# A change to a kernel

A Trainium2 kernel in raw Bass. Each change is traced through the code before it is run; then its result is given, and at the end why.

## The inputs

From the reference program:

~~~python
kernel_name = 'mk_adj_preln_d2_adj_r2_7d0e90'
~~~

The reference program's inputs, by name, type and shape:

~~~text
x: float32 [16, 512, 128]
adj: float32 [512, 512]
L0_gnn_alpha_train: float32 [512]
L0_gnn_w: float32 [128, 128]
L0_gnn_d: float32 [128]
L0_gnn_fc_in_w: float32 [128, 128]
L0_gnn_fc_in_b: float32 [128]
L1_gnn_Wc: float32 [128, 128]
L1_gnn_bc: float32 [128]
L1_gnn_g1: float32 [128]
L1_gnn_be1: float32 [128]
L1_gnn_Wq: float32 [128, 128]
L1_gnn_Wk: float32 [128, 128]
L1_gnn_Wv: float32 [128, 128]
L1_gnn_Wo: float32 [128, 128]
L1_gnn_bo: float32 [128]
L1_gnn_g2: float32 [128]
L1_gnn_be2: float32 [128]
L1_gnn_W1: float32 [128, 256]
L1_gnn_b1: float32 [256]
L1_gnn_W2: float32 [256, 128]
L1_gnn_b2: float32 [128]
L1_gnn_g3: float32 [128]
L1_gnn_be3: float32 [128]
~~~

## The kernel

This version passes the check below. Parts that the changes do not touch are left out, as marked.

~~~python
from contextlib import ExitStack
from math import comb
import concourse.bass as bass
from concourse import mybir
F32 = mybir.dt.float32
F32R = mybir.dt.float32r
BF16 = mybir.dt.bfloat16
ALU = mybir.AluOpType
ACT = mybir.ActivationFunctionType
AX = mybir.AxisListType
BATCH, N, D = 16, 512, 128
P = 128
NT = N // P
STEPS = 8
DT = 1.0 / STEPS
HEADS = 4
HD = D // HEADS
HID = 2 * D
HT = HID // P
EPS = 1e-5
GROUP = 3
MASKED = 1e30
TINY = 1e-15
UNITS = NT * HEADS
assert (STEPS + 1) == GROUP * GROUP and BATCH % 2 == 0
def at_least(eng, semaphore, value):
    if isinstance(value, int) and value <= 0:
        return
    eng.wait_ge(semaphore, value)
def rounds(eng, body, first_full, after_full, last):
    for r in range(first_full):
        body(r, r % 2, r // 2)
    with eng.Fori(first_full // 2, after_full // 2) as half:
        body(2 * half, 0, half)
        body(2 * half + 1, 1, half)
    for r in range(after_full, last):
        body(r, r % 2, r // 2)
def within(r, low, high):
    return low <= r <= high if isinstance(r, int) else True
class Shared:
    pass
def two_layers(nc, x, adj, alpha, w, d, fc_w, fc_b, Wc, bc, g1, be1, Wq, Wk, Wv, Wo, bo, g2, be2, W1, b1, W2, b2,
# ... lines 43 to 45 left out
    with ExitStack() as whole:
        def tensor(ctx, name, shape, dt=F32):
            return ctx.enter_context(nc.sbuf_tensor(name, shape, dt))
        def sem(name):
            return whole.enter_context(nc.semaphore(name))
        psum = [whole.enter_context(nc.psum_tensor(f"bank{i}", [P, N], F32)) for i in range(8)]
        waited = (sem("dve_waited"), sem("pool_waited"))
# ... lines 53 to 70 left out
        one.stats = tensor(whole, "stats_a", [P, NT, 6])
        one.mv = tensor(whole, "mv_a", [P, NT, 2])
# ... lines 73 to 84 left out
        one.stats_ready = sem("a_stats")
        one.mv_ready = sem("a_mv")
# ... lines 87 to 93 left out
def y_moments(dve, one, y, b, dve_waited):
    at_least(dve, one.mv_ready, b)
    for t in range(NT):
        last = dve.bn_stats(one.stats[:, t, :], y[:, bass.ds(b * N + t * D, D)])
    last.then_inc(one.stats_ready, 1)
    dve.wait_ge(one.stats_ready, b + 1)
    at_least(dve, one.scales, 2 * b)
    dve.sem_inc(dve_waited, 1)
    for t in range(NT):
        last = dve.bn_aggr(one.mv[:, t, :], one.stats[:, t, :])
    last.then_inc(one.mv_ready, 1)
def inverse_root(pool, b, mv, mv_ready, var_eps, rstd, pool_step, used_sem, used, exponent, pool_waited):
    pool.wait_ge(mv_ready, b + 1)
    at_least(pool, pool_step, 2 * b)
    at_least(pool, used_sem, used)
    pool.sem_inc(pool_waited, 1)
    pool.tensor_scalar(var_eps[:, :], mv[:, :, 1], EPS, None, ALU.add).then_inc(pool_step, 1)
    pool.wait_ge(pool_step, 2 * b + 1)
    pool.tensor_tensor(out=rstd[:, :], in0=var_eps[:, :], in1=exponent[:, :], op=ALU.pow).then_inc(pool_step, 1)
def h_scales(pool, one, b, s, exponent, pool_waited):
    inverse_root(pool, b, one.mv, one.mv_ready, one.var_eps, one.rstd[s], one.pool_step, one.h_ready, NT * (b - 1),
                 exponent, pool_waited)
    pool.wait_ge(one.pool_step, 2 * b + 2)
    pool.tensor_tensor(out=one.mean_rstd[:, :], in0=one.mv[:, :, 0], in1=one.rstd[s][:, :],
                       op=ALU.mult).then_inc(one.scales, 1)
    pool.wait_ge(one.scales, 2 * b + 1)
    pool.tensor_tensor(out=one.shift[s][:, :], in0=one.mean_rstd[:, :], in1=one.minus_one[:, :],
                       op=ALU.mult).then_inc(one.scales, 1)
def normalise(act, one, y, b, s, t, used_sem):
    if t == 0:
        act.wait_ge(one.scales, 2 * b + 2)
        at_least(act, used_sem, b - 1)
    act.activation(one.h[s][:, t, :], y[:, bass.ds(b * N + t * D, D)], ACT.Relu,
                   scale=one.rstd[s][:, t:t + 1], bias=one.shift[s][:, t:t + 1]).then_inc(one.h_ready, 1)
def layer0(nc, whole, tensor, sem, psum, x_dram, adj, alpha, w, d, fc_w, fc_b, rows, weights, mlp, one,
           y, adjT, mask, ident, ones, exponent, two_over_lam, waited):
    dve_waited, pool_waited = waited
    with ExitStack() as ctx:
        def sb(name, shape, dt=F32):
            return tensor(ctx, name, shape, dt)
# ... lines 134 to 136 left out
        fc_in = sb("fc_in", [P, D])
        b_in = sb("b_in", [P, 1])
        P3T = sb("P3T", [P, NT, N])
# ... lines 140 to 149 left out
        W = powers[:, 1, 0:D]
        B = sb("B", [P, GROUP, GROUP, D])
        B_parts = [sb(f"B_{part}", [P, GROUP, GROUP, D], F32R) for part in ("hi", "lo")]
        U = sb("U", [P, NT, STEPS + 1])
# ... lines 154 to 157 left out
        S = sb("S", [P, NT, N])
# ... lines 159 to 174 left out
        x_in = [sb(f"x_in{i}", [P, NT, D]) for i in range(2)]
        stats = sb("stats", [P, NT, 6])
        mv = [sb(f"mv{i}", [P, NT, 2]) for i in range(2)]
# ... lines 178 to 191 left out
        PT_parts, P2T_parts = (PT_hi, PT_lo), (P2T_hi, P2T_lo)
        loaded = sem("adj_loaded")
        small_loaded = sem("small_loaded")
        x_loaded = [sem(f"x_loaded{i}") for i in range(2)]
# ... lines 196 to 199 left out
        P_ready = sem("P_ready")
        PT_psum = sem("PT_psum")
        PT_ready = sem("PT_ready")
# ... lines 203 to 209 left out
        FW_psum = sem("FW_psum")
        B_step = sem("B_step")
        P2_psum = sem("P2_psum")
        P2_ready = sem("P2_ready")
        P3_psum = sem("P3_psum")
        P3_ready = sem("P3_ready")
        U_psum = sem("U_psum")
        U_ready = sem("U_ready")
# ... lines 218 to 222 left out
        S_ready = sem("S_ready")
# ... lines 224 to 235 left out
        stats_ready = sem("stats_ready")
        mv_ready = sem("mv_ready")
        ln_pool = sem("ln_pool")
# ... lines 239 to 243 left out
        PT_hi_ready, PT_lo_ready, B_hi_ready, B_lo_ready = (
            sem(n) for n in ("PT_hi_ready", "PT_lo_ready", "B_hi_ready", "B_lo_ready"))
        C_psum = sem("C_psum")
        C2_ready = sem("C2_ready")
        Y1_psum = sem("Y1_psum")
        Y1_ready = sem("Y1_ready")
        Y0_psum = sem("Y0_psum")
        y_ready = sem("y_ready")
        SQ_BANK = psum[7]
        def products(left, right):
            (left_hi, left_lo), (right_hi, right_lo) = left, right
            return (left_hi, right_hi), (left_hi, right_lo), (left_lo, right_hi)
        ident_tiles = ident[:, :].unsqueeze(1).broadcast_to([P, NT, D])
        n_B = sum(STEPS - j for j in range(STEPS))
        def diagonal_of(tile):
            a = tile[:, :, 0:D]
            step = list(map(list, a.ap))
            step[1][0] += D
            return bass.AP(tensor=a.tensor, offset=a.offset, ap=step)
        with nc.Block() as block:
            @block.sync
            def _(sp):
# ... lines 266 to 270 left out
                sp.dma_start(w_in[:, :], w).then_inc(small_loaded, 16)
                sp.dma_start(fc_in[:, :], fc_w).then_inc(small_loaded, 16)
                sp.dma_start(d_in[:, :], d.rearrange("(p o) -> p o", o=1)).then_inc(small_loaded, 16)
                sp.dma_start(b_in[:, :], fc_b.rearrange("(p o) -> p o", o=1)).then_inc(small_loaded, 16)
                def load_layer1_weights():
                    for n, row in enumerate(rows):
                        sp.dma_start(one.row_in[:, n, :], row.rearrange("(o d) -> o d", o=1)
                                     ).then_inc(one.rows_loaded, 16)
                    for tile, source in zip((one.Wcs, one.Wqs, one.Wks, one.Wvs, one.Wos), weights):
                        sp.dma_start(tile[:, :], source).then_inc(one.weights_loaded, 16)
                    W1, W2, b1 = mlp
                    sp.dma_start(one.W1s[:, :], W1).then_inc(one.mlp_loaded, 16)
                    sp.dma_start(one.W2s[:, :, :], W2.rearrange("(j p) d -> p j d", p=P)).then_inc(one.mlp_loaded, 16)
                    sp.dma_start(one.b1s[:, :], b1.rearrange("(j p) -> p j", p=P),
                                 allow_slow_non_contiguous=True).then_inc(one.mlp_loaded, 16)
                def load_x(b, s, half):
                    at_least(sp, x0_ready, b - 1)
                    at_least(sp, x_bias_ready, b - 1)
                    sp.dma_start(x_in[s][:, :, :], x_dram[:, bass.ds(b, 1), :, :].rearrange("p b t d -> p (b t) d")
                                 ).then_inc(x_loaded[s], 16)
                    if isinstance(b, int) and b == 1:
                        load_layer1_weights()
                rounds(sp, load_x, 2, BATCH, BATCH)
            @block.gpsimd
            def _(pool):
# ... lines 296 to 302 left out
                def scales(b, s):
# ... lines 304 to 314 left out
                    pool.wait_ge(ln_pool, 4 * b + 3)
                    pool.sem_inc(pool_waited, 1)
                    pool.tensor_scalar(shift_ln[s][:, :], mean_rstd[s][:, :], -1.0, None,
                                       ALU.mult).then_inc(ln_pool, 1)
                def round_(r, s, half):
                    if within(r, 0, BATCH - 2):
                        scales(r + 1, 1 - s)
                    b = r
                    pool.wait_ge(bias_ready, 1)
                    at_least(pool, y_ready, NT * (b - 1))
                    pool.tensor_tensor(out=x_bias[s][:, :, :], in0=x_in[s][:, :, :], in1=bias[:, :, :],
                                       op=ALU.add).then_inc(x_bias_ready, 1)
                scales(0, 0)
                rounds(pool, round_, 2, BATCH - 2, BATCH)
# ... lines 329 to 332 left out
            def _(pe):
# ... lines 334 to 343 left out
                pe.matmul(psum[5][:, 0:D], wT[:, :], dwT[:, :], start=True, stop=True).then_inc(weff_psum, 1)
                pe.wait_ge(P_ready, 2 * NT)
                for mt in range(NT):
                    pe.wait_ge(adjT_ready, mt + 1)
# ... lines 348 to 351 left out
                for k in range(1, STEPS + 1):
                    pe.wait_ge(power_ready, k)
                    pe.matmul(psum[5][:, 0:D + 1], W, powers[:, k - 1, :], start=True,
                              stop=True).then_inc(power_psum, 1)
                pe.wait_ge(PT_ready, NT)
                for mt in range(NT):
                    for k in range(NT):
                        last = pe.matmul(psum[mt][:, :], Pn[:, k, mt * P:(mt + 1) * P], PT[:, k, :],
                                         start=k == 0, stop=k == NT - 1)
                    last.then_inc(P2_psum, 1)
                pe.wait_ge(S_ready, 2)
                pe.matmul(SQ_BANK[:, 0:1], ones[:, :], row_sum[:, :], start=True, stop=True).then_inc(sum_psum, 1)
                pe.wait_ge(power_ready, STEPS + 1)
                for k in range(STEPS + 1):
                    last = pe.matmul(psum[4 + k // NT][:, k % NT * D:(k % NT + 1) * D], fc_in[:, :],
                                     powers[:, k, 0:D], start=True, stop=True)
                last.then_inc(FW_psum, 1)
                pe.wait_ge(P2_ready, NT)
                for mt in range(NT):
                    for k in range(NT):
                        last = pe.matmul(psum[mt][:, :], Pn[:, k, mt * P:(mt + 1) * P], P2T[:, k, :],
                                         start=k == 0, stop=k == NT - 1)
                    last.then_inc(P3_psum, 1)
                pe.wait_ge(P3_ready, NT)
                def U_columns(g):
                    pe.wait_ge(U_ready, g + 1)
                    for nt in range(NT):
                        if g == 0:
                            for j, op in enumerate((PT, P2T, P3T)):
                                for k in range(NT):
                                    last = pe.matmul(psum[0][:, 4 * nt + j:4 * nt + j + 1],
                                                     op[:, k, nt * P:(nt + 1) * P], U[:, k, 0:1],
                                                     start=k == 0, stop=k == NT - 1)
                        else:
                            n_cols = 3 if g == 1 else 2
                            for k in range(NT):
                                last = pe.matmul(psum[0][:, 4 * nt:4 * nt + n_cols],
                                                 P3T[:, k, nt * P:(nt + 1) * P],
                                                 U[:, k, 3 * g - 2:3 * g - 2 + n_cols],
                                                 start=k == 0, stop=k == NT - 1)
                    last.then_inc(U_psum, 1)
                def bias_rows():
                    pe.wait_ge(U_ready, GROUP + 1)
                    pe.wait_ge(beta_ready, STEPS + 1)
                    for nt in range(NT):
                        pe.transpose(psum[1][0:STEPS + 1, nt * P:(nt + 1) * P], U[:, nt, :], ident[:, :])
                    pe.transpose(psum[2][0:STEPS + 1, 0:D], beta[:, :], ident[:, :]).then_inc(rows_psum, 1)
                def bias_part():
                    pe.wait_ge(rows_ready, 2)
                    for nt in range(NT):
                        last = pe.matmul(psum[3][:, nt * D:(nt + 1) * D], U_rows[:, nt * P:(nt + 1) * P],
                                         beta_rows[:, :], start=True, stop=True)
                    last.then_inc(bias_psum, 1)
                U_columns(0)
                pe.wait_ge(B_step, STEPS + 1 + n_B)
                def square(r, s, mt):
                    if mt == 0:
                        pe.wait_ge(trace_step, 3 * r + 1)
                    else:
                        pe.wait_ge(square_ready, NT * r + mt)
                    for k in range(NT):
                        last = pe.matmul(SQ_BANK[:, :], Sq[s][:, k, mt * P:(mt + 1) * P], Sq[s][:, k, :],
                                         start=k == 0, stop=k == NT - 1)
                    last.then_inc(square_psum, 1)
                def node_product(bank, s, power_parts):
                    for k in range(NT):
                        for n, (x, p) in enumerate(products(x0_parts[s], power_parts)):
                            last = pe.matmul(bank[:, :], x[:, k, :], p[:, k, :], start=k == 0 and n == 0,
                                             stop=k == NT - 1 and n == 2)
                    return last
                def eigenvalue():
# ... lines 423 to 435 left out
                    pe.matmul(psum[4][:, NT:NT + 2], ones[:, :], quotient[:, :], start=True,
                              stop=True).then_inc(quotient_psum, 1)
                def round_(r, s, half):
                    enters, leaves, squares = within(r, 0, BATCH - 1), within(r, 1, BATCH), within(r, 0, BATCH - 1)
                    if isinstance(r, int) and r == 1:
# ... lines 441 to 460 left out
                    if enters:
# ... lines 462 to 468 left out
                        at_least(pe, T_lo_ready[1], r)
                        node_product(psum[5], s, PT_parts).then_inc(T_psum[1], 1)
                    first = isinstance(r, int) and r == 0
                    if first:
# ... lines 473 to 489 left out
                    if enters:
                        at_least(pe, T_lo_ready[2], r)
                        node_product(psum[6], s, P2T_parts).then_inc(T_psum[2], 1)
                    if squares:
                        square(r, s, 2)
# ... lines 495 to 507 left out
            def _(act):
                act.wait_ge(small_loaded, 16 * 5)
                act.activation(a_exp[:, :], alpha_in[:, :], ACT.Exp, scale=-1.0).then_inc(alpha_exp, 1)
                for mt in range(NT):
                    act.wait_ge(adjT_psum, mt + 1)
                    act.activation(adjT[:, mt, :], psum[mt][:, :], ACT.Copy).then_inc(adjT_ready, 1)
                for mt in range(NT):
                    act.wait_ge(PT_psum, mt + 1)
                    act.activation(PT[:, mt, :], psum[mt][:, :], ACT.Copy).then_inc(PT_ready, 1)
                for mt in range(NT):
                    act.wait_ge(P2_psum, mt + 1)
                    act.activation(P2T[:, mt, :], psum[mt][:, :], ACT.Copy).then_inc(P2_ready, 1)
                act.wait_ge(PT_ready, NT)
                act.wait_ge(S_ready, 3)
                act.activation(PT_parts[0][:, :, :], PT[:, :, :], ACT.Copy).then_inc(PT_hi_ready, 1)
                for mt in range(NT):
                    act.wait_ge(P3_psum, mt + 1)
                    act.activation(P3T[:, mt, :], psum[mt][:, :], ACT.Copy).then_inc(P3_ready, 1)
                act.wait_ge(P2_ready, NT)
                act.activation(P2T_parts[0][:, :, :], P2T[:, :, :], ACT.Copy).then_inc(PT_hi_ready, 1)
                def enter(b, s):
                    act.wait_ge(ln_pool, 4 * b + 4)
                    at_least(act, T_psum[2], b - 1)
                    at_least(act, x0_lo_ready, b - 1)
                    for t in range(NT):
                        last = act.activation(x0[s][:, t, :], x_in[s][:, t, :], ACT.Relu,
                                              scale=rstd[s][:, t:t + 1], bias=shift_ln[s][:, t:t + 1])
                    last.then_inc(x0_ready, 1)
                    act.wait_ge(x0_ready, b + 1)
                    act.activation(x0_parts[s][0][:, :, :], x0[s][:, :, :], ACT.Copy).then_inc(x0_hi_ready, 1)
                def T_hi(m, b, s):
                    act.wait_ge(T_psum[m], b + 1)
                    act.activation(T_parts[s][m][0][:, :], psum[4 + m][:, :], ACT.Copy).then_inc(T_hi_ready[m], 1)
                def square_out(r, s, mt):
                    act.wait_ge(square_psum, NT * r + mt + 1)
                    if mt == 0:
                        act.wait_ge(trace_step, 3 * r + 3)
                    act.activation(Sq[1 - s][:, mt, :], SQ_BANK[:, :], ACT.Copy,
                                   scale=trace_inv2[:, 0:1]).then_inc(square_ready, 1)
                def round_(r, s, half):
                    enters, leaves, squares = within(r, 0, BATCH - 1), within(r, 1, BATCH), within(r, 0, BATCH - 1)
                    if leaves:
                        for nt in range(NT):
                            act.wait_ge(C_psum, NT * (r - 1) + nt + 1)
                            act.activation(C2[:, nt, :], psum[nt][:, 2 * D:3 * D], ACT.Copy).then_inc(C2_ready, 1)
                    if enters:
                        T_hi(0, r, s)
# ... lines 555 to 557 left out
                    if leaves:
                        for nt in range(NT):
                            act.wait_ge(Y1_psum, NT * (r - 1) + nt + 1)
                            act.activation(Y1[:, nt, :], psum[nt][:, D:2 * D], ACT.Copy).then_inc(Y1_ready, 1)
                    if squares:
                        square_out(r, s, 1)
                    if within(r, 0, BATCH - 2):
                        enter(r + 1, 1 - s)
                    if enters:
                        T_hi(2, r, s)
                    if squares:
                        square_out(r, s, 2)
                        square_out(r, s, 3)
                enter(0, 0)
                act.wait_ge(B_step, STEPS + 1 + n_B)
                act.activation(B_parts[0][:, :, :, :], B[:, :, :, :], ACT.Copy).then_inc(B_hi_ready, 1)
                rounds(act, round_, 2, BATCH - 2, BATCH + 1)
                for b in range(2):
                    for t in range(NT):
                        normalise(act, one, y, b, b, t, one.h_ready)
            @block.vector
            def _(dve):
                dve.wait_ge(alpha_exp, 1)
                dve.tensor_scalar(a_one[:, :], a_exp[:, :], 1.0, None, ALU.add).then_inc(dve_setup, 1)
                dve.wait_ge(dve_setup, 1)
                dve.reciprocal(a_sig[:, :], a_one[:, :]).then_inc(dve_setup, 1)
                dve.wait_ge(dve_setup, 2)
                dve.tensor_scalar(edge_scale[:, :], a_sig[:, :], 0.5 * DT, None, ALU.mult).then_inc(dve_setup, 1)
                dve.tensor_scalar(self_scale[:, :], a_sig[:, :], -0.5 * DT, 1.0 - DT, ALU.mult,
                                  ALU.add).then_inc(dve_setup, 1)
                dve.wait_ge(dve_setup, 4)
                dve.wait_ge(ident_ready, 1)
                dve.wait_ge(loaded, 16 * NT)
                for t in range(NT):
                    dve.tensor_scalar(Pn[:, t, :], A[:, t, :], edge_scale[:, t:t + 1], None,
                                      ALU.mult).then_inc(P_ready, 1)
                for t in range(NT):
                    block_t = Pn[:, t, t * P:(t + 1) * P]
                    dve.wait_ge(P_ready, NT)
                    dve.scalar_tensor_tensor(out=block_t, in0=ident[:, :], scalar=self_scale[:, t:t + 1],
                                             in1=block_t, op0=ALU.mult, op1=ALU.add).then_inc(P_ready, 1)
                dve.tensor_scalar(d_clip[:, :], d_in[:, :], 0.0, 1.0, ALU.max, ALU.min).then_inc(dve_setup, 1)
                dve.wait_ge(dve_setup, 5)
# ... lines 601 to 611 left out
                for k in range(2, STEPS + 1):
                    dve.wait_ge(power_psum, k)
                    dve.tensor_copy(powers[:, k, :], psum[5][:, 0:D + 1]).then_inc(power_ready, 1)
                dve.memset(U[:, :, 0:1], 1.0).then_inc(U_ready, 1)
                dve.wait_ge(power_ready, STEPS + 1)
                for j in range(STEPS + 1):
                    dve.tensor_scalar(beta[:, j:j + 1], powers[:, STEPS - j, D:D + 1], float(comb(STEPS, j)), None,
                                      ALU.mult).then_inc(beta_ready, 1)
                dve.wait_ge(adjT_ready, NT)
                dve.tensor_tensor(out=S[:, :, :], in0=A[:, :, :], in1=adjT[:, :, :], op=ALU.add).then_inc(S_ready, 1)
                dve.wait_ge(S_ready, 1)
                dve.tensor_reduce(row_sum[:, :], S[:, :, :].rearrange("p t n -> p (t n)"), AX.X,
                                  ALU.add).then_inc(S_ready, 1)
                dve.tensor_scalar(mask[:, :, :], A[:, :, :], 0.0, MASKED, ALU.is_le, ALU.mult).then_inc(S_ready, 1)
                dve.wait_ge(FW_psum, 1)
                at = {}
                count = 0
                for j in range(STEPS + 1):
                    k = STEPS - j
                    count += 1
                    at[j] = count
                    dve.tensor_scalar(B[:, j % GROUP, j // GROUP, :], psum[4 + k // NT][:, k % NT * D:(k % NT + 1) * D],
                                      float(comb(STEPS, j)), None, ALU.mult).then_inc(B_step, 1)
                for i in range(STEPS):
                    for j in range(STEPS - i):
                        dve.wait_ge(B_step, at[j])
                        count += 1
                        at[j] = count
                        Bj = B[:, j % GROUP, j // GROUP, :]
                        dve.scalar_tensor_tensor(out=Bj, in0=powers[:, i, 0:D], scalar=DT * comb(i + j, j), in1=Bj,
                                                 op0=ALU.mult, op1=ALU.add).then_inc(B_step, 1)
                dve.wait_ge(sum_psum, 1)
                dve.tensor_scalar(shift[:, :], SQ_BANK[:, 0:1], 0.5 / N, TINY, ALU.mult,
                                  ALU.add).then_inc(S0_ready, 1)
                dve.tensor_scalar(S[:, :, :], S[:, :, :], 0.5, None, ALU.mult).then_inc(S0_ready, 1)
                dve.wait_ge(S0_ready, 2)
                dve.tensor_copy(Sq[0][:, :, :], S[:, :, :]).then_inc(S0_ready, 1)
                dve.wait_ge(S0_ready, 3)
                for t in range(NT):
                    dve.scalar_tensor_tensor(out=Sq[0][:, t, t * P:(t + 1) * P], in0=ident[:, :],
                                             scalar=shift[:, 0:1], in1=S[:, t, t * P:(t + 1) * P],
                                             op0=ALU.mult, op1=ALU.add).then_inc(S0_ready, 1)
                dve.wait_ge(S0_ready, 3 + NT)
                dve.tensor_tensor_reduce(diagonal[:, :, :], diagonal_of(Sq[0]).bitcast(F32), ident_tiles, 1.0, 0.0, ALU.mult,
                                         ALU.add, trace_part[:, :]).then_inc(trace_part_ready, 1)
                def x_moments(b, s, half):
                    dve.wait_ge(x_loaded[s], 16 * (half + 1))
                    at_least(dve, mv_ready, b)
                    for t in range(NT):
                        last = dve.bn_stats(stats[:, t, :], x_in[s][:, t, :])
                    last.then_inc(stats_ready, 1)
                    dve.wait_ge(stats_ready, b + 1)
                    at_least(dve, ln_pool, 4 * (b - 1))
                    dve.sem_inc(dve_waited, 1)
                    for t in range(NT):
                        last = dve.bn_aggr(mv[s][:, t, :], stats[:, t, :])
                    last.then_inc(mv_ready, 1)
                def x0_lo(b, s):
                    dve.wait_ge(x0_hi_ready, b + 1)
                    dve.tensor_tensor(out=x0_parts[s][1][:, :, :], in0=x0[s][:, :, :],
                                      in1=x0_parts[s][0][:, :, :].bitcast(F32), op=ALU.subtract
                                      ).then_inc(x0_lo_ready, 1)
                def T_lo(m, b, s):
                    dve.wait_ge(T_hi_ready[m], b + 1)
                    dve.tensor_tensor(out=T_parts[s][m][1][:, :], in0=psum[4 + m][:, :],
                                      in1=T_parts[s][m][0][:, :].bitcast(F32), op=ALU.subtract
                                      ).then_inc(T_lo_ready[m], 1)
                def eigenvalue():
                    dve.tensor_reduce(v[:, :], Sq[0][:, :, :].bitcast(F32), AX.X, ALU.add).then_inc(v_ready, 1)
                    dve.wait_ge(Sv_psum, 1)
                    dve.tensor_copy(Sv[:, :], psum[4][:, 0:NT]).then_inc(Sv_step, 1)
# ... lines 683 to 688 left out
                    for c, bank in enumerate((psum[5], psum[6], psum[7])):
                        cols = min(N, ROWS * D - c * N)
                        dve.wait_ge(one.rows_spread, c + 1)
                        dve.tensor_copy(one.bc_all[:, :, :].rearrange("p r d -> p (r d)")[:, c * N:c * N + cols],
                                        bank[:, 0:cols]).then_inc(one.rows_copied, 1)
                    dve.wait_ge(quotient_psum, 1)
                    dve.tensor_scalar(quotient_all[:, :], psum[4][:, NT:NT + 2], TINY, None, ALU.max).then_inc(lam_step, 1)
# ... lines 696 to 698 left out
                    dve.tensor_scalar(lam[:, :], quotient_all[:, 0:1], den_inv[:, 0:1], 1e-8, ALU.mult,
                                      ALU.add).then_inc(lam_step, 1)
                    dve.wait_ge(lam_step, 3)
                    dve.reciprocal(lam_inv[:, :], lam[:, :]).then_inc(lam_step, 1)
# ... lines 703 to 712 left out
                    for b in range(2):
                        y_moments(dve, one, y, b, dve_waited)
                def round_(r, s, half):
                    enters, leaves, squares = within(r, 0, BATCH - 1), within(r, 1, BATCH), within(r, 0, BATCH - 1)
                    if isinstance(r, int) and r == BATCH:
                        eigenvalue()
                    if squares:
                        dve.wait_ge(trace_psum, r + 1)
                        dve.tensor_scalar(trace[:, :], SQ_BANK[:, 0:1], TINY, None, ALU.max).then_inc(trace_step, 1)
                        dve.wait_ge(trace_step, 3 * r + 1)
                        dve.reciprocal(trace_inv[:, :], trace[:, :]).then_inc(trace_step, 1)
# ... lines 724 to 742 left out
                    if leaves:
                        dve.wait_ge(x_bias_ready, r)
                        for nt in range(NT):
                            dve.wait_ge(Y0_psum, NT * (r - 1) + nt + 1)
                            dve.tensor_tensor(out=y[:, bass.ds((r - 1) * N + nt * D, D)], in0=psum[nt][:, 0:D],
                                              in1=x_bias[1 - s][:, nt, :], op=ALU.add).then_inc(y_ready, 1)
                    if squares:
                        dve.wait_ge(square_ready, NT * (r + 1))
                        dve.tensor_tensor_reduce(diagonal[:, :, :], diagonal_of(Sq[1 - s]).bitcast(F32), ident_tiles, 1.0, 0.0,
                                                 ALU.mult, ALU.add, trace_part[:, :]).then_inc(trace_part_ready, 1)
                def U_out(g):
                    n_cols = 2 if g == 2 else 3
                    dve.wait_ge(U_psum, g + 1)
                    dve.tensor_copy(U[:, :, 3 * g + 1:3 * g + 1 + n_cols],
                                    psum[0][:, 0:4 * NT].rearrange("p (t c) -> p t c", c=4)[:, :, 0:n_cols]
                                    ).then_inc(U_ready, 1)
                def bias_rows_out():
                    dve.wait_ge(rows_psum, 1)
                    dve.tensor_copy(U_rows[:, :], psum[1][0:STEPS + 1, :]).then_inc(rows_ready, 1)
                    dve.tensor_copy(beta_rows[:, :], psum[2][0:STEPS + 1, 0:D]).then_inc(rows_ready, 1)
                def bias_and_B_out():
                    dve.wait_ge(B_hi_ready, 1)
                    dve.tensor_tensor(out=B_parts[1][:, :, :, :], in0=B[:, :, :, :],
                                      in1=B_parts[0][:, :, :, :].bitcast(F32), op=ALU.subtract).then_inc(B_lo_ready, 1)
                    dve.wait_ge(bias_psum, 1)
                    dve.tensor_copy(bias[:, :, :].rearrange("p t d -> p (t d)"), psum[3][:, :]).then_inc(bias_ready, 1)
                x_moments(0, 0, 0)
                U_out(0)
                for n, (whole_power, parts) in enumerate(((PT, PT_parts), (P2T, P2T_parts))):
                    dve.wait_ge(PT_hi_ready, n + 1)
                    dve.tensor_tensor(out=parts[1][:, :, :], in0=whole_power[:, :, :],
                                      in1=parts[0][:, :, :].bitcast(F32), op=ALU.subtract).then_inc(PT_lo_ready, 1)
                    if n == 0:
                        x0_lo(0, 0)
                rounds(dve, round_, 2, BATCH - 2, BATCH + 1)
AT_X1, AT_X1T, AT_X1T_OUT, AT_K, AT_Q, AT_K_HI, AT_Q_HI, AT_K_LO, AT_Q_LO = 1, 2, 3, 4, 5, 5, 6, 6, 7
AT_V, AT_V_OUT = 13, 14
AT_CONV, AT_CONV_OUT, AT_Z, AT_Z_OUT, AT_Z_MOMENTS, AT_Z_STD = 5, 9, 10, 11, 12, 14
AT_Y_MOMENTS, AT_H = 9, 12
AT_RINV, AT_SPREAD, AT_SPREAD_OUT, AT_O, AT_PROJ, AT_Z2, AT_Z2_MOMENTS, AT_Z2_STD = 0, 2, 2, 8, 10, 11, 13, 15
TURN_LAG = 3
VALUES_LAG = 8
DVE_COPIES = (0, 1, 2, 7, 15)
RING = 8
TURNED = 8
STACKS = 4
ROWS = 9
def copied(by_dve, batch, unit):
    mine = [u for u in range(UNITS) if (u in DVE_COPIES) == by_dve]
    return len(mine) * batch + sum(u <= unit for u in mine)
def layer1(nc, whole, tensor, sem, psum, one, out_dram, y, adjT, mask, ident, ones, exponent, two_over_lam, waited):
    dve_waited, pool_waited = waited
    Lnorm = adjT
    x2 = tensor(whole, "x2", [P, BATCH * N])
# ... lines 797 to 802 left out
    def all_tiles(row):
        return bc_all[:, row:row + 1, :].broadcast_to([P, NT, D])
    def flat(t):
        return t[:, :, :].rearrange("p t d -> p (t d)")
    with ExitStack() as ctx:
        def sb(name, shape, dt=F32):
            return tensor(ctx, name, shape, dt)
# ... lines 810 to 824 left out
        bounce = [[nc.dram_tensor(f"bounce_{n}{i}", (2, P, N), F32, kind="Internal").ap() for i in range(2)]
# ... lines 826 to 858 left out
        A_BANK, B_BANK = psum[4], psum[5]
        STACK_DMAS = 2 * STACKS * 16
        def parts(r):
            return within(r, 0, BATCH - 1), within(r, 1, BATCH), within(r, 2, BATCH + 1)
        def copy_wait(eng, batch, unit):
            by_dve = unit in DVE_COPIES
            at_least(eng, copied_dve if by_dve else copied_act, copied(by_dve, batch, unit))
# ... lines 866 to 868 left out
                def stack(p, s, half):
                    for n, (tile, ready, parts_of, written) in enumerate((
                            (k_stack, k_lo_ready, k_parts, k_written), (q_stack, q_lo_ready, q_parts, q_written))):
                        sp.wait_ge(ready, p + 1)
                        sp.dma_start(bounce[n][s].rearrange("a p n -> p a n"), parts_of[:, :, :].bitcast(F32)
                                     ).then_inc(written[s], 16)
                        sp.wait_ge(written[s], 16 * (half + 1))
                        for j, part in enumerate(((0, 1, 0, 1), (0, 0, 1, 1))[n]):
                            sp.dma_start(tile[s][j * HD:(j + 1) * HD, :, :].bitcast(F32),
                                         bounce[n][s][part, :, :].rearrange("(h d) n -> d h n", h=HEADS)
                                         ).then_inc(stacked[s], 16)
# ... lines 880 to 882 left out
                def root(b, mv, mv_sem, ve, rstd, pool_sem, used_sem, used):
                    inverse_root(pool, b, mv, mv_sem, ve, rstd, pool_sem, used_sem, used, exponent, pool_waited)
                def norm_z(b):
                    pool.wait_ge(z_std_ready, b + 1)
                    pool.tensor_tensor(out=z_gain[:, :, :], in0=z_std[:, :, :], in1=all_tiles(G1),
                                       op=ALU.mult).then_inc(z_gain_ready, 1)
                    pool.wait_ge(z_gain_ready, b + 1)
                    at_least(pool, x1_ready, b)
                    pool.tensor_tensor(out=z_norm[:, :, :], in0=z_gain[:, :, :], in1=all_tiles(BE1),
                                       op=ALU.add).then_inc(z_norm_ready, 1)
                def z_root(b):
                    root(b, mv_b, b_mv, ve_b, rstd_b, b_pool, z_std_ready, b)
# ... lines 895 to 924 left out
                def scores(a, s, u, half):
                    if u == 0:
                        pe.wait_ge(stacked[s], STACK_DMAS * half)
                    at_least(pe, masked, UNITS * a + u - 1)
                    t, head = divmod(u, HEADS)
                    pe.matmul(psum[u % 2][:, :], q_stack[s][:, head, t * P:(t + 1) * P], k_stack[s][:, head, :],
                              start=True, stop=True).then_inc(scores_psum, 1)
                def turn(batch, u):
                    pe.wait_ge(exp_done, UNITS * batch + u + 1)
                    if isinstance(batch, int) and batch == 0 and u < 2:
                        pass
                    elif u < 2:
                        copy_wait(pe, batch - 1, u - 2 + UNITS)
                    else:
                        copy_wait(pe, batch, u - 2)
                    for mt in range(NT):
                        last = pe.transpose(psum[2 + u % 2][:, mt * P:(mt + 1) * P],
                                            prob[u % RING][:, mt * P:(mt + 1) * P], ident[:, :])
                    last.then_inc(turned_psum, 1)
# ... lines 944 to 961 left out
                def conv(b, s, k):
                    pe.wait_ge(h_ready, NT * b + k + 1)
                    if k == 0:
                        at_least(pe, x1T_ready, b)
                    last = pe.matmul(A_BANK[:, :], h[s][:, k, :], Lnorm[:, k, :], start=k == 0, stop=k == NT - 1)
                    if k == NT - 1:
                        last.then_inc(conv_psum, 1)
                def conv_weights(b):
                    pe.wait_ge(conv_ready, b + 1)
                    for t in range(NT):
                        last = pe.matmul(A_BANK[:, t * D:(t + 1) * D], convT[:, t * P:(t + 1) * P], Wcs[:, :],
                                         start=True, stop=True)
                    last.then_inc(z_psum, 1)
# ... lines 975 to 1034 left out
                def copy_turned(batch, u):
                    act.wait_ge(turned_psum, UNITS * batch + u + 1)
                    act.activation(probT[u % TURNED][:, :, :].rearrange("p t n -> p (t n)"), psum[2 + u % 2][:, :],
                                   ACT.Copy).then_inc(copied_act, 1)
                def conv_out(b):
                    act.wait_ge(conv_psum, b + 1)
                    act.activation(convT[:, :], A_BANK[:, :], ACT.Copy).then_inc(conv_ready, 1)
# ... lines 1042 to 1088 left out
                def moments(b, source, stats, stats_sem, mv, mv_sem, used_sem):
                    at_least(dve, mv_sem, b)
                    for t in range(NT):
                        last = dve.bn_stats(stats[:, t, :], source(t))
                    last.then_inc(stats_sem, 1)
                    dve.wait_ge(stats_sem, b + 1)
                    at_least(dve, used_sem, b)
                    dve.sem_inc(dve_waited, 1)
                    for t in range(NT):
                        last = dve.bn_aggr(mv[:, t, :], stats[:, t, :])
                    last.then_inc(mv_sem, 1)
                def standardise(out, src, mv, rstd, done):
                    for t in range(NT):
                        last = dve.tensor_scalar(out[:, t, :], src[:, t, :], mv[:, t, 0:1], rstd[:, t:t + 1],
                                                 ALU.subtract, ALU.mult)
                    last.then_inc(done, 1)
                def z_out(b):
                    dve.wait_ge(z_psum, b + 1)
                    at_least(dve, z_std_ready, b)
                    dve.tensor_tensor(out=z[:, :, :], in0=A_BANK[:, :].rearrange("p (t d) -> p t d", d=D),
                                      in1=all_tiles(BC), op=ALU.add).then_inc(z_ready, 1)
                def z_moments(b):
                    dve.wait_ge(z_ready, b + 1)
                    moments(b, lambda t: z[:, t, :], stats_b, b_stats, mv_b, b_mv, z_std_ready)
                def z_standard(b):
                    dve.wait_ge(b_pool, 2 * b + 2)
                    at_least(dve, z_gain_ready, b)
                    standardise(z_std, z, mv_b, rstd_b, z_std_ready)
                def copy_turned(batch, u):
                    dve.wait_ge(turned_psum, UNITS * batch + u + 1)
                    dve.tensor_copy(probT[u % TURNED][:, :, :].rearrange("p t n -> p (t n)"),
                                    psum[2 + u % 2][:, :]).then_inc(copied_dve, 1)
# ... lines 1121 to 1192 left out
        def sb(name, shape, dt=F32):
            return tensor(ctx, name, shape, dt)
# ... lines 1195 to 1214 left out
            def _(sp):
                def store(b, s, half):
                    sp.wait_ge(result_ready, b + 1)
                    sp.dma_start(out_dram[:, bass.ds(b, 1), :, :].rearrange("p b t d -> p (b t) d"),
                                 result[s][:, :, :]).then_inc(stored[s], 16)
                rounds(sp, store, 2, BATCH, BATCH)
                for s in range(2):
                    sp.wait_ge(stored[s], 16 * (BATCH // 2))
            @block.gpsimd
            def _(pool):
                def tiles(t, b):
                    return t[:, bass.ds(b * N, N)].rearrange("p (t d) -> p t d", d=D)
                def round_(r, s, half):
                    if within(r, 0, BATCH - 1):
                        at_least(pool, z3_ready, r - 1)
                        pool.tensor_tensor(out=x2_b2[s][:, :, :], in0=tiles(x2, r), in1=all_tiles(B2),
                                           op=ALU.add).then_inc(x2_b2_ready, 1)
                    if within(r, 1, BATCH):
                        b = r - 1
                        inverse_root(pool, b, mv3[1 - s], mv3_ready, ve3, rstd3[1 - s], pool3, result_ready, b - 1,
                                     exponent, pool_waited)
                        pool.tensor_tensor(out=y_be3[1 - s][:, :, :], in0=tiles(y, b), in1=all_tiles(BE3),
                                           op=ALU.add).then_inc(y_be3_ready, 1)
# ... lines 1238 to 1241 left out
                def transpose(b, s):
                    pe.wait_ge(x2_now_ready, b + 1)
                    at_least(pe, x2T_ready, b - 1)
                    for t in range(NT):
                        last = pe.transpose(psum[s][:, t * P:(t + 1) * P], x2_now[s][:, t, :], ident[:, :])
                    last.then_inc(x2T_psum, 1)
# ... lines 1248 to 1269 left out
                def fetch(b, s):
                    at_least(act, x2T_psum, b - 1)
                    act.activation(flat(x2_now[s]), x2[:, bass.ds(b * N, N)], ACT.Copy).then_inc(x2_now_ready, 1)
                def transposed_out(b, s):
                    act.wait_ge(x2T_psum, b + 1)
                    act.activation(x2T[s][:, :], psum[s][:, :], ACT.Copy).then_inc(x2T_ready, 1)
                def round_(r, s, half):
                    if within(r, 0, BATCH - 1):
                        for j in range(HT):
                            act.wait_ge(hid_psum, HT * r + j + 1)
                            act.activation(gelu[s][:, j, :], psum[2 + HT * s + j][:, :], ACT.Gelu,
                                           bias=b1s[:, j:j + 1]).then_inc(gelu_ready, 1)
                    if within(r, 0, BATCH - 2):
                        transposed_out(r + 1, 1 - s)
                    if within(r, 0, BATCH - 3):
                        fetch(r + 2, s)
# ... lines 1286 to 1331 left out
_INS = ["x", "adj", "L0_gnn_alpha_train", "L0_gnn_w", "L0_gnn_d", "L0_gnn_fc_in_w", "L0_gnn_fc_in_b",
# ... lines 1333 to 1335 left out
def kernel(**inputs):
# ... lines 1337 to 1342 left out
    for name in _INS:
        a = _np.ascontiguousarray(inputs[name])
        arrays[f"in_{name}_dram"] = a
        args.append(nc.dram_tensor(f"in_{name}_dram", a.shape, _mybir.dt.from_np(a.dtype), kind="ExternalInput").ap())
    args.append(nc.dram_tensor("out_dram", (BATCH, N, D), _mybir.dt.float32, kind="ExternalOutput").ap())
# ... lines 1348 to 1350 left out
~~~

## The check

Each version is built for the chip and then run in the instruction-level simulator with its race detector on. The run must end, and the outputs must be finite and agree with the reference within bounds. A version can fail by a data race, a semaphore race, a deadlock, NaN or inf, wrong values, a read of memory that it has not written, or a refusal by the build. The simulator fills memory that was never written with NaN and refuses most reads of bytes that still belong to an earlier tile. The race detector takes semaphore waits and drains, with what follows from them, as order. Queue order serves between TensorE's matmuls and transposes, except in the row-tile case below; on another engine it does not order a compute instruction's write after an earlier compute instruction's read, whatever the distance. It also counts as data races, when nothing orders them, two engines on one PSUM bank and 32-partition quadrant, reads included; two matmuls from different row tiles of one tiling mode into one bank and quadrant; and two Pool instructions in which different Q7 cores both read or both write the same 16 partitions, the cores being counted from each operand's start partition. A wait on an engine's compute instruction covers its earlier compute instructions. Most reads of SBUF or PSUM bytes last written under another tensor's name are refused, padding included.

## Change 1, to the kernel above

~~~diff
--- before.py
+++ after.py
@@ -367,31 +367,25 @@
                                      powers[:, k, 0:D], start=True, stop=True)
                 last.then_inc(FW_psum, 1)
                 pe.wait_ge(P2_ready, NT)
+                def U_columns(g):
+                    op, first, n_cols = ((P2T, 0, 2), (P3T, 1, 3), (P3T, 4, 2))[g]
+                    pe.wait_ge(U_ready, g + 2)
+                    for nt in range(NT):
+                        for k in range(NT):
+                            last = pe.matmul(psum[6][:, 128 + 4 * nt:128 + 4 * nt + n_cols] if g == 0 else
+                                             psum[0][:, 4 * nt:4 * nt + n_cols],
+                                             op[:, k, nt * P:(nt + 1) * P], U[:, k, first:first + n_cols],
+                                             start=k == 0, stop=k == NT - 1)
+                    last.then_inc(U_psum, 1)
+                U_columns(0)
                 for mt in range(NT):
                     for k in range(NT):
                         last = pe.matmul(psum[mt][:, :], Pn[:, k, mt * P:(mt + 1) * P], P2T[:, k, :],
                                          start=k == 0, stop=k == NT - 1)
                     last.then_inc(P3_psum, 1)
                 pe.wait_ge(P3_ready, NT)
-                def U_columns(g):
-                    pe.wait_ge(U_ready, g + 1)
-                    for nt in range(NT):
-                        if g == 0:
-                            for j, op in enumerate((PT, P2T, P3T)):
-                                for k in range(NT):
-                                    last = pe.matmul(psum[0][:, 4 * nt + j:4 * nt + j + 1],
-                                                     op[:, k, nt * P:(nt + 1) * P], U[:, k, 0:1],
-                                                     start=k == 0, stop=k == NT - 1)
-                        else:
-                            n_cols = 3 if g == 1 else 2
-                            for k in range(NT):
-                                last = pe.matmul(psum[0][:, 4 * nt:4 * nt + n_cols],
-                                                 P3T[:, k, nt * P:(nt + 1) * P],
-                                                 U[:, k, 3 * g - 2:3 * g - 2 + n_cols],
-                                                 start=k == 0, stop=k == NT - 1)
-                    last.then_inc(U_psum, 1)
                 def bias_rows():
-                    pe.wait_ge(U_ready, GROUP + 1)
+                    pe.wait_ge(U_ready, GROUP + 2)
                     pe.wait_ge(beta_ready, STEPS + 1)
                     for nt in range(NT):
                         pe.transpose(psum[1][0:STEPS + 1, nt * P:(nt + 1) * P], U[:, nt, :], ident[:, :])
@@ -402,7 +396,6 @@
                         last = pe.matmul(psum[3][:, nt * D:(nt + 1) * D], U_rows[:, nt * P:(nt + 1) * P],
                                          beta_rows[:, :], start=True, stop=True)
                     last.then_inc(bias_psum, 1)
-                U_columns(0)
                 pe.wait_ge(B_step, STEPS + 1 + n_B)
                 def square(r, s, mt):
                     if mt == 0:
@@ -517,14 +510,6 @@
                 for mt in range(NT):
                     act.wait_ge(P2_psum, mt + 1)
                     act.activation(P2T[:, mt, :], psum[mt][:, :], ACT.Copy).then_inc(P2_ready, 1)
-                act.wait_ge(PT_ready, NT)
-                act.wait_ge(S_ready, 3)
-                act.activation(PT_parts[0][:, :, :], PT[:, :, :], ACT.Copy).then_inc(PT_hi_ready, 1)
-                for mt in range(NT):
-                    act.wait_ge(P3_psum, mt + 1)
-                    act.activation(P3T[:, mt, :], psum[mt][:, :], ACT.Copy).then_inc(P3_ready, 1)
-                act.wait_ge(P2_ready, NT)
-                act.activation(P2T_parts[0][:, :, :], P2T[:, :, :], ACT.Copy).then_inc(PT_hi_ready, 1)
                 def enter(b, s):
                     act.wait_ge(ln_pool, 4 * b + 4)
                     at_least(act, T_psum[2], b - 1)
@@ -535,6 +520,15 @@
                     last.then_inc(x0_ready, 1)
                     act.wait_ge(x0_ready, b + 1)
                     act.activation(x0_parts[s][0][:, :, :], x0[s][:, :, :], ACT.Copy).then_inc(x0_hi_ready, 1)
+                act.wait_ge(PT_ready, NT)
+                act.wait_ge(S_ready, 3)
+                act.activation(PT_parts[0][:, :, :], PT[:, :, :], ACT.Copy).then_inc(PT_hi_ready, 1)
+                enter(0, 0)
+                for mt in range(NT):
+                    act.wait_ge(P3_psum, mt + 1)
+                    act.activation(P3T[:, mt, :], psum[mt][:, :], ACT.Copy).then_inc(P3_ready, 1)
+                act.wait_ge(P2_ready, NT)
+                act.activation(P2T_parts[0][:, :, :], P2T[:, :, :], ACT.Copy).then_inc(PT_hi_ready, 1)
                 def T_hi(m, b, s):
                     act.wait_ge(T_psum[m], b + 1)
                     act.activation(T_parts[s][m][0][:, :], psum[4 + m][:, :], ACT.Copy).then_inc(T_hi_ready[m], 1)
@@ -568,7 +562,6 @@
                     if squares:
                         square_out(r, s, 2)
                         square_out(r, s, 3)
-                enter(0, 0)
                 act.wait_ge(B_step, STEPS + 1 + n_B)
                 act.activation(B_parts[0][:, :, :, :], B[:, :, :, :], ACT.Copy).then_inc(B_hi_ready, 1)
                 rounds(act, round_, 2, BATCH - 2, BATCH + 1)
@@ -623,6 +616,21 @@
                 dve.tensor_reduce(row_sum[:, :], S[:, :, :].rearrange("p t n -> p (t n)"), AX.X,
                                   ALU.add).then_inc(S_ready, 1)
                 dve.tensor_scalar(mask[:, :, :], A[:, :, :], 0.0, MASKED, ALU.is_le, ALU.mult).then_inc(S_ready, 1)
+                def x_moments(b, s, half):
+                    dve.wait_ge(x_loaded[s], 16 * (half + 1))
+                    at_least(dve, mv_ready, b)
+                    for t in range(NT):
+                        last = dve.bn_stats(stats[:, t, :], x_in[s][:, t, :])
+                    last.then_inc(stats_ready, 1)
+                    dve.wait_ge(stats_ready, b + 1)
+                    at_least(dve, ln_pool, 4 * (b - 1))
+                    dve.sem_inc(dve_waited, 1)
+                    for t in range(NT):
+                        last = dve.bn_aggr(mv[s][:, t, :], stats[:, t, :])
+                    last.then_inc(mv_ready, 1)
+                x_moments(0, 0, 0)
+                dve.wait_ge(P_ready, 2 * NT)
+                dve.tensor_reduce(U[:, :, 1], Pn[:, :, :], AX.X, ALU.add).then_inc(U_ready, 1)
                 dve.wait_ge(FW_psum, 1)
                 at = {}
                 count = 0
@@ -654,18 +662,6 @@
                 dve.wait_ge(S0_ready, 3 + NT)
                 dve.tensor_tensor_reduce(diagonal[:, :, :], diagonal_of(Sq[0]).bitcast(F32), ident_tiles, 1.0, 0.0, ALU.mult,
                                          ALU.add, trace_part[:, :]).then_inc(trace_part_ready, 1)
-                def x_moments(b, s, half):
-                    dve.wait_ge(x_loaded[s], 16 * (half + 1))
-                    at_least(dve, mv_ready, b)
-                    for t in range(NT):
-                        last = dve.bn_stats(stats[:, t, :], x_in[s][:, t, :])
-                    last.then_inc(stats_ready, 1)
-                    dve.wait_ge(stats_ready, b + 1)
-                    at_least(dve, ln_pool, 4 * (b - 1))
-                    dve.sem_inc(dve_waited, 1)
-                    for t in range(NT):
-                        last = dve.bn_aggr(mv[s][:, t, :], stats[:, t, :])
-                    last.then_inc(mv_ready, 1)
                 def x0_lo(b, s):
                     dve.wait_ge(x0_hi_ready, b + 1)
                     dve.tensor_tensor(out=x0_parts[s][1][:, :, :], in0=x0[s][:, :, :],
@@ -751,10 +747,11 @@
                         dve.tensor_tensor_reduce(diagonal[:, :, :], diagonal_of(Sq[1 - s]).bitcast(F32), ident_tiles, 1.0, 0.0,
                                                  ALU.mult, ALU.add, trace_part[:, :]).then_inc(trace_part_ready, 1)
                 def U_out(g):
-                    n_cols = 2 if g == 2 else 3
+                    first, n_cols = ((2, 2), (4, 3), (7, 2))[g]
+                    bank = psum[6][:, 128:128 + 4 * NT] if g == 0 else psum[0][:, 0:4 * NT]
                     dve.wait_ge(U_psum, g + 1)
-                    dve.tensor_copy(U[:, :, 3 * g + 1:3 * g + 1 + n_cols],
-                                    psum[0][:, 0:4 * NT].rearrange("p (t c) -> p t c", c=4)[:, :, 0:n_cols]
+                    dve.tensor_copy(U[:, :, first:first + n_cols],
+                                    bank.rearrange("p (t c) -> p t c", c=4)[:, :, 0:n_cols]
                                     ).then_inc(U_ready, 1)
                 def bias_rows_out():
                     dve.wait_ge(rows_psum, 1)
@@ -766,14 +763,14 @@
                                       in1=B_parts[0][:, :, :, :].bitcast(F32), op=ALU.subtract).then_inc(B_lo_ready, 1)
                     dve.wait_ge(bias_psum, 1)
                     dve.tensor_copy(bias[:, :, :].rearrange("p t d -> p (t d)"), psum[3][:, :]).then_inc(bias_ready, 1)
-                x_moments(0, 0, 0)
-                U_out(0)
                 for n, (whole_power, parts) in enumerate(((PT, PT_parts), (P2T, P2T_parts))):
                     dve.wait_ge(PT_hi_ready, n + 1)
+                    dve.wait_ge((P2_psum, P3_psum)[n], NT)
                     dve.tensor_tensor(out=parts[1][:, :, :], in0=whole_power[:, :, :],
                                       in1=parts[0][:, :, :].bitcast(F32), op=ALU.subtract).then_inc(PT_lo_ready, 1)
                     if n == 0:
                         x0_lo(0, 0)
+                        U_out(0)
                 rounds(dve, round_, 2, BATCH - 2, BATCH + 1)
 AT_X1, AT_X1T, AT_X1T_OUT, AT_K, AT_Q, AT_K_HI, AT_Q_HI, AT_K_LO, AT_Q_LO = 1, 2, 3, 4, 5, 5, 6, 6, 7
 AT_V, AT_V_OUT = 13, 14
~~~

### Trace

1. The hunks in order.
 - PE: `U_columns` is rewritten and moved ahead of the P3 matmuls. Group 0 uses `P2T` on U columns 0:2 and writes `psum[6]` columns 128 to 143. Groups 1 and 2 use `P3T` and `psum[0]`. The wait is now `U_ready >= g + 2`.
 - PE: `bias_rows` waits for `GROUP + 2`, and the old call `U_columns(0)` after P3 goes.
 - ACT: the PT_hi, P3T and P2T_hi block moves below the definition of `enter`, and `enter(0, 0)` now sits between PT_hi and the P3T copies.
 - DVE: `x_moments` and its first call move up, before `FW_psum`. A new `tensor_reduce` of `Pn` writes `U[:, :, 1]` and increments `U_ready`.
 - DVE: `U_out` gets new columns and bank.
 - DVE: the tail loses `x_moments(0, 0, 0)`, gains waits on `P2_psum` and `P3_psum`, and calls `U_out(0)` after `x0_lo(0, 0)`.

2. Do the powers still come out? Column 0 is ones. The reduce sums `Pn[:, t, :]` over its free axis, which gives P·1 for row t*128+p. The old code formed the same column as `PT[:, k, nt*P:...]` transposed times ones. Group 0 applies P² to columns 0 and 1, giving P²·1 and P³·1, and `U_out(0)` stores two columns from 2. Group 1 applies P³ to columns 1 to 3, giving powers 4, 5, 6, stored from 4. Group 2 applies P³ to columns 4 and 5, giving 7 and 8, stored from 7. All nine columns are filled with the right powers.

3. Do the `U_ready` counts fit? The memset makes 1, the reduce 2, `U_out(0)` 3, `U_out(1)` 4 and `U_out(2)` 5. PE waits 2, 3 and 4 for groups 0, 1 and 2, then 5 in `bias_rows`. Every increment is DVE's, so each count names one instruction.

4. Is the new reduce legal and ordered? `Pn` is [128, 4, 512] in SBUF and the reduction over X leaves [128, 4], which is the shape of `U[:, :, 1]` with a step of 9. `dve.wait_ge(P_ready, 2 * NT)` covers the four scalings and the four diagonal updates. The Trainium skill's VectorE page limits `tensor_reduce` to the free axis, which is the axis used. Nothing is wrong there.

5. Is `P2T` complete when PE reads it? `pe.wait_ge(P2_ready, NT)` stands just above the definition of `U_columns`, and ACT increments `P2_ready` on each of four copies. The operand is whole.

6. Who else uses bank 6 around the new matmul? Earlier on PE:
 `for k in range(STEPS + 1): ... psum[4 + k // NT][:, k % NT * D:(k % NT + 1) * D]`.
 For k = 0 to 3 the bank is 4, for k = 4 to 7 it is 5, and for k = 8 it is 6 at columns 0 to 127. The new output starts at column 128, so the bytes are disjoint. The bank is the same, and all 128 partitions, hence all four quadrants, are the same.

7. Who reads k = 8? DVE, after `dve.wait_ge(FW_psum, 1)`, runs `for j in range(STEPS + 1)` with `k = STEPS - j`. The first trip has j = 0 and k = 8, so `in0` is `psum[6][:, 0:128]`. The second has k = 7 in `psum[5]`, and the last has k = 0 in `psum[4]`. The only read of bank 6 here is the first instruction after the wait, and it increments `B_step` to 1.

8. Does anything hold PE's write to bank 6 behind that read? After `last.then_inc(FW_psum, 1)` PE meets three points before the first matmul of group 0:
 - `pe.wait_ge(P2_ready, NT)`, incremented by ACT after `P2_psum`. ACT's path to it waits for no `B_step`.
 - `pe.wait_ge(U_ready, 2)`, met by the reduce, which DVE issues before `dve.wait_ge(FW_psum, 1)`. It says nothing of an instruction that comes later on DVE.
 - No other wait. `pe.wait_ge(B_step, STEPS + 1 + n_B)` comes only after P3 and is too late.
 So DVE's read of `psum[6]` and PE's sixteen matmuls into `psum[6]` are both released by roughly the same moment, with no edge in either direction. The skill's PSUM page says that a TensorE write and a VectorE read in one bank and quadrant collide even at disjoint columns, and asks for a semaphore guard by bank. The suspicion leads to a failure.

9. Could the opposite order rescue it, with the write always before the read? That would need DVE to wait for `U_psum`, or for a later count of PE's, before its j = 0 instruction. The wait `dve.wait_ge(U_psum, g + 1)` sits in `U_out(0)`, far down the tail. The pair stays unordered. In the old code group 0 wrote `psum[0]` after `P3_ready`, and DVE's FW reads touched only banks 4 to 6.

10. Later use of bank 6: `node_product(psum[6], s, P2T_parts)` in round 0 against `U_out(0)`'s read. The printed PE order has a `first` block before that product. Its lines 473 to 489 are left out, so where `U_columns(1)` with its wait for `U_ready >= 3` stands is not visible. Step 8 does not depend on it.

11. Can the moved blocks deadlock? ACT's `enter(0, 0)` waits `ln_pool >= 4`, from Pool's `scales(0, 0)` (partly left out), which starts from DVE's moments. Those are now issued before `FW_psum`, and the only wait inside them on work from outside DVE is `x_loaded[0] >= 16`. DVE's tail waits `P2_psum`, then `x0_hi_ready >= 1` from that same `enter`, then `U_psum >= 1`, which PE reaches without ACT's P3T copies. The trip n = 1 waits `PT_hi_ready >= 2` and `P3_psum >= 4`; PE issues P3 after group 0 with no wait on the tail, and ACT follows it. No cycle shows.

12. Accumulation in bank 6: every group 0 chain starts with `start=k == 0` and ends before the next begins. A later start clears bits over the bank but not data, so finished columns stay. FW's k = 8 data also stays.

13. The `P2_psum` and `P3_psum` waits in the tail guard the low parts' storage, whose declarations are not printed. They only add order, so no finding rests on them.

14. Weighing: arithmetic, counts and progress hold on the printed lines. The fault met first is the pair of DVE's `tensor_scalar` for j = 0 reading `psum[6]` and PE's `U_columns(0)` writing `psum[6]`. The detector goes by waits and counts one bank and quadrant shared by two engines as a data race. The forecast is a data race report on bank 6 early in layer 0.

Verdict before the run: it fails with a data race (chance of passing: 4 in 100).

### Result

The version failed with a data race.

~~~text
PsumBankConflict: PSUM bank conflict (core 0): DVE READ(bank6) and the earlier PE WRITE(bank6) both use PSUM bank 6, partitions 0-31, and nothing orders them: the earlier instruction is PE instruction #78 and engine DVE is only synchronized with PE instructions through #68.
Prior Instruction I-361 :  PE Matmult out=[dt.float32@bank6_set+136:[[512, 128], [1, 2]]] in=[dt.float32@U_set+9:[[36, 128], [1, 2]], dt.float32@P2T_set+768:[[2048, 128], [1, 128]]] start_tensor_calc=False stop_tensor_calc=False tile_size=(128, 128) tile_position=(0, 0) 
Current Instruction I-1473 : DVE TensorScalarPtr wait:S[FW_psum]>=1 out=[dt.float32@B_set:[[1152, 128], [1, 128]]] in=[dt.float32@bank6_set:[[512, 128], [1, 128]], 1] op0=AluOpType.mult reverse0=False op1=AluOpType.bypass reverse1=False apply_transpose=False is_tensor_scalar_addr=False is_scalar_tensor_tensor=False is_tensor_tensor_scan=False negate_second_output=False  update:S[B_step]++1
~~~

## Trying a fix

Step 8 found this. I-1473 is DVE's j = 0 read of bank 6; I-361 is PE's group 0 matmul for nt = 2, k = 1 (offset 136 = 128 + 8). PE must wait for `B_step >= 1`, the completion of that only read.

~~~diff
--- before.py
+++ after.py
@@ -378,4 +378,5 @@
                                              start=k == 0, stop=k == NT - 1)
                     last.then_inc(U_psum, 1)
+                pe.wait_ge(B_step, 1)
                 U_columns(0)
                 for mt in range(NT):
~~~

DVE's j = 0 instruction gives `B_step` its first count, so PE's bank 6 writes follow the read. It needs only `FW_psum`, which PE increments earlier, and moments and a reduce that need nothing from group 0, so no cycle arises. All `B_step` increments are DVE's. The remaining risk is hidden lines: round 0's `psum[6]` product likely follows `U_ready >= 3` in the `first` block, and storage shared with the moved `enter(0, 0)` is not printed. Chance of passing: 85 in 100.

The patched version passed the check.

The run confirms that `pe.wait_ge(B_step, 1)` closes the race and adds no deadlock; the patched version was not run on a chip. The patch cures the fault and keeps the whole change. It gives up only the overlap of PE's group 0, and the P3 matmuls behind it, with DVE's j = 0 read. Issuing the new reduce after j = 0 would serve too (untried). The try's remark on the `first` block guessed at left-out lines.

## Why change 1 failed

The deciding rule is that two engines must not use one PSUM bank and quadrant with nothing ordering them, whatever the columns. It stands in the message and in the Trainium skill's PSUM page, which measured TensorE writes against VectorE reads colliding at disjoint columns, with wrong data read and status 1004. The old code was safe because group 0 ran in `psum[0]`, after `P3_ready`. A chip is exposed whenever the two overlap in time (not run).

The trace in hindsight. The forecast was right, for the right cause. Steps 6 to 8 decided it.

Step 1 says group 0 "writes `psum[6]` columns 128 to 143". With n_cols = 2 the last column written is 141, and 130, 131, 134, 135, 138 and 139 are skipped. Step 8 says PE "meets three points"; its own list holds two waits, `P2_ready` and `U_ready`.

Step 10 rested on left-out lines, and step 11 partly on `scales`. Step 13 left the declarations of the low parts open. The failing result stops too early to settle them. The patched version keeps the tail's waits and the moved blocks and passes, which settles the deadlock doubt and the order on bank 6 in the simulator, though not what the left-out lines hold.

To carry over. When PE work is moved in time or into another PSUM bank, list every other engine's reads and writes of that bank in the same quadrants, whatever the columns, and find the wait that orders each one before or after the new write.
